# A change to a kernel

A Trainium2 kernel in raw Bass. Each change is traced through the code before it is run; then its result is given, and at the end why.

## The inputs

From the reference program:

~~~python
kernel_name = 'mk_adj_ffn_d2_adj_r2_ed9d74'
~~~

The reference program's inputs, by name, type and shape:

~~~text
x: float32 [16, 512, 128]
adj: float32 [16, 512, 512]
L0_gnn_W: float32 [128, 128]
L0_gnn_b: float32 [128]
L0_ffn_weight: float32 [128, 128]
L0_ffn_bias: float32 [128]
L1_gnn_w_se: float32 [3, 128]
L1_gnn_b_se: float32 [3]
L1_gnn_conv1_w: float32 [128, 128, 1]
L1_gnn_bn1_g: float32 [128]
L1_gnn_bn1_b: float32 [128]
L1_gnn_bn1_m: float32 [128]
L1_gnn_bn1_v: float32 [128]
L1_gnn_conv2_w: float32 [128, 128, 17]
L1_gnn_bn2_g: float32 [128]
L1_gnn_bn2_b: float32 [128]
L1_gnn_bn2_m: float32 [128]
L1_gnn_bn2_v: float32 [128]
L1_gnn_w_msg: float32 [128, 128]
L1_gnn_b_msg: float32 [128]
L1_gnn_w_ih: float32 [384, 256]
L1_gnn_b_ih: float32 [384]
L1_gnn_w_hh: float32 [384, 128]
L1_gnn_b_hh: float32 [384]
L1_ffn_ln_w: float32 [128]
L1_ffn_ln_b: float32 [128]
L1_ffn_W: float32 [128, 128]
L1_ffn_b: float32 [128]
~~~

## The kernel

This version passes the check below. Parts that the changes do not touch are left out, as marked.

~~~python
from contextlib import ExitStack
import concourse.bass as bass
from concourse import mybir
# ... lines 4 to 9 stand in the diff
P = 128
B, N, C = 16, 512, 128
NT = N // P
TAPS = 17
# ... lines 14 to 18 left out
ITERS = 30
STEP = 0.01
GT = 8
GROUPS = B * NT // GT
GN = GT * P
NSE = 3
# ... lines 25 to 38 stand in the diff
def settle(eng, passed):
    eng.sem_inc(passed, 1)
def tiles(ap):
    return ap.rearrange("p (t c) -> p t c", c=C)
def phases(ap):
    return ap.rearrange("p (m s) -> p s m", s=2)
def spread(col, n, width):
    return col.rearrange("p (t o) -> p t o", o=1).broadcast_to([P, n, width])
def build(nc, x, adj, w0, b0, wf, bf, w_se, b_se, conv1_w, bn1, conv2_w, bn2, w_msg, b_msg,
          w_ih, b_ih, w_hh, b_hh, ln_w, ln_b, w1, b1, out):
    with ExitStack() as ctx:
        def sb(name, shape, dt=F32):
            return ctx.enter_context(nc.sbuf_tensor(name, shape, dt))
        def sem(name):
            return ctx.enter_context(nc.semaphore(name))
# ... lines 54 to 67 stand in the diff
        def split(name, shape):
            return sba(name + "_h", shape, F32R), sba(name + "_l", shape, F32R)
        work = sba("work", [P, 20 * N])
        def piece(first, count):
            return work[:, first * N:(first + count) * N]
# ... lines 73 to 76 left out
        nat = tiles(work[:, 12 * N + C * TAPS:20 * N])
        N_W0, N_WF, N_W1, N_MSG, N_IH, N_HH, N_CONV1, N_SE = 0, 1, 2, 3, 4, 10, 13, 14
# ... lines 79 to 123 left out
        t_ring = [sb(f"t_ring{r}", [P, GN])[:] for r in range(2)]
        u_ring = [sb(f"u_ring{r}", [P, GN])[:] for r in range(2)]
        g_ring = [sb(f"g_ring{r}", [P, GN])[:] for r in range(4)]
        h_ring = [sb(f"h_ring{r}", [P, GN])[:] for r in range(4)]
        g_ring += [sb(f"g_ring{r}", [P, GN])[:] for r in range(4, GROUPS)]
        psum = ctx.enter_context(nc.psum_tensor("psum", [P, 8, N], F32))
# ... lines 130 to 136 stand in the diff
        s_const = sem("s_const")
        s_ident = sem("s_ident")
        s_fold = sem("s_fold")
# ... lines 140 to 143 left out
        s_wturn0 = sem("s_wturn0")
        s_wfull = sem("s_wfull")
        s_wturn = sem("s_wturn")
        s_whigh = sem("s_whigh")
        s_wlow = sem("s_wlow")
# ... lines 149 to 155 stand in the diff
        s_adjt_odd = sem("s_adjt_odd")
        s_deg = sem("s_deg")
        s_dinv = sem("s_dinv")
# ... lines 159 to 190 left out
        s_conv_pre = sem("s_conv_pre")
# ... lines 192 to 199 left out
        s_x_nmp_lo = sem("s_x_nmp_lo")
# ... lines 201 to 203 left out
        s_r = sem("s_r")
        s_z_ps = sem("s_z_ps")
        s_z = sem("s_z")
# ... lines 207 to 214 left out
        s_x3 = sem("s_x3")
        f_mm = sem("f_mm")
        f_tanh = sem("f_tanh")
        f_u = sem("f_u")
        f_silu = sem("f_silu")
# ... lines 220 to 228 stand in the diff
        f_half = sem("f_half")
        f_out_half = sem("f_out_half")
        s_store = sem("s_store")
# ... lines 232 to 257 left out
        FILLS = 8
        SUM_FILLS = 2
        sum_nat = [tiles(conv_pre[:]), tiles(n_act[:])]
        def embedding():
            at = 3 * C
# ... lines 263 to 277 left out
        def slots(eng, slot, first=EARLY, apart=1):
            for k in range(first, GROUPS):
                slot(0, k)
            for it in range(1, apart):
                for k in range(GROUPS):
                    slot(it, k)
            with eng.Fori(apart, ITERS) as it:
                for k in range(GROUPS):
                    slot(it, k)
            for k in range(GROUPS):
                slot(ITERS, k)
        def loaded(c, q):
            return (c + 2 - q) * 16
        def later(b):
# ... lines 292 to 301 stand in the diff
            if k >= lag:
                if isinstance(it, int) and it == ITERS:
                    return None
                return it, k - lag, it * GROUPS + (k - lag)
            if isinstance(it, int) and it == 0:
                return None
            return it - 1, k - lag + GROUPS, (it - 1) * GROUPS + (k - lag + GROUPS)
        @block.sync
        def _(sp):
# ... lines 311 to 318 left out
            for dst, src in ((nat[:, N_W0, :], w0), (nat[:, N_WF, :], wf),
                             (bcol[:, B0:B0 + 1], col(b0)), (bcol[:, BF:BF + 1], col(bf))):
                sp.dma_start(dst, src).then_inc(s_first, 16)
            for dst, src in weights:
                sp.dma_start(dst, src).then_inc(s_wload, 16)
            for row, v in ((lnw_row, ln_w), (lnb_row, ln_b), (bmsg_row, b_msg)):
                sp.dma_start(row[:], v.rearrange("(o c) -> o c", o=1).broadcast_to([P, C])).then_inc(s_small, 16)
# ... lines 326 to 332 left out
            for k in range(GROUPS - 1):
                sp.wait_ge(f_out, k + 1)
                sp.dma_start(out_dram[:, GT * k:GT * k + GT, :], y_all[:, GT * k:GT * k + GT, :]).then_inc(s_store, 16)
            for h in range(2):
                part = slice(B * NT - GT + NT * h, B * NT - GT + NT * h + NT)
                sp.wait_ge(f_out_half, h + 1)
                sp.dma_start(out_dram[:, part, :], y_all[:, part, :]).then_inc(s_store, 16)
            sp.wait_ge(s_store, 16 * (GROUPS + 1))
        @block.gpsimd
        def _(pool):
# ... lines 343 to 345 left out
            def vectors():
# ... lines 347 to 349 left out
                def link(ins):
                    count[0] += 1
                    ins.then_inc(s_chain, 1)
                    pool.wait_ge(s_chain, count[0])
# ... lines 354 to 358 left out
                pool.tensor_tensor(pair(SH1), pair(BE1), pair(U0), ALU.subtract)
                link(pool.tensor_tensor(pair(S0), pair(BR), pair(HR), ALU.add))
                pool.tensor_scalar(pair(RZB), pair(S0), 0.5, None, ALU.mult)
                pool.tensor_scalar(bcol[:, HNB:HNB + 1], bcol[:, HN:HN + 1], 0.5, None, ALU.mult).then_inc(s_vectors, 1)
            def rstd(w, n):
                pool.wait_ge(s_stat[w], n + 1)
                settle(pool, s_passed_pool)
                pool.tensor_scalar(ln_ve[:, w, :], ln_stat[:, w, :, 2], 1.0 / C, EPS, ALU.mult, ALU.add).then_inc(s_rs[w], 1)
                pool.wait_ge(s_rs[w], 2 * n + 1)
                pool.tensor_tensor(ln_rs[:, w, :], ln_ve[:, w, :], half_neg[:, 0:NT], ALU.pow).then_inc(s_rs[w], 1)
# ... lines 369 to 390 stand in the diff
                    pool.wait_ge(s_h1, 2 * b + 1)
                    if c is not None:
                        pool.wait_ge(s_xs, c + 1)
                    inner = slice(EDGE, EDGE + INNER)
                    odd = phases(h_full[:])[:, 1, inner]
                    for k in range(2):
                        even = phases(h_full[:, 2 * k:2 * k + 2 * (EDGE + INNER)])[:, 0, inner]
                        ins = pool.tensor_tensor(diff[:, k, inner], even, odd, ALU.subtract)
                    ins.then_inc(s_diff, 1)
                    pool.wait_ge(s_diff_hi, b + 1)
                    pool.tensor_tensor(diff_s[1][:, :, inner], diff[:, :, inner], diff_s[0][:, :, inner].bitcast(F32),
                                       ALU.subtract).then_inc(s_diff_lo, 1)
                    for w in range(2):
                        pool.wait_ge(s_emb_sg, 2 * b + w + 1)
                        pool.tensor_tensor(emb_f[w][0][:], emb_f[w][0][:], emb_f[w][1][:], ALU.mult).then_inc(s_emb_v, 1)
                if b is None and c is not None:
                    pool.wait_ge(s_wload, 16 * NWEIGHTS)
                    pool.wait_ge(s_xs, 1)
                    for k in range(SUM_FILLS):
                        even, odd = (conv2_nat[:, :, 8 * k + h:8 * k + h + 7:2].rearrange("p i t -> p t i") for h in range(2))
                        pool.tensor_tensor(sum_nat[k], even, odd, ALU.add).then_inc(s_sums, 1)
# ... lines 412 to 419 left out
                        pool.wait_ge(s_norm[1], c + 1)
                    edges(b, p, 0)
# ... lines 422 to 429 stand in the diff
                    rstd(2, c)
                if l1:
                    pool.wait_ge(s_x_conv, 2 * b + 2)
                    wait(pool, s_z_ps, b)
# ... lines 434 to 443 stand in the diff
                    pool.wait_ge(s_deg, 3 * d + 3)
                    wait(pool, s_x1, d)
                    pool.tensor_tensor(deg0[:, 2, :], deg0[:, 1, :], half_neg[:, 0:NT], ALU.pow).then_inc(s_dinv, 1)
# ... lines 447 to 453 stand in the diff
                for _ in range(count):
                    pe.matmul(bank[bk][:, 0:P], ident[:], ident[:], start=True, stop=True)
# ... lines 456 to 458 left out
            for j in range(2):
                m = pe.transpose(bank[CONV][:, C * j:C * j + C], nat[:, N_W0 + j, :], ident[:])
            m.then_inc(s_wturn0, 1)
            def spread_vectors():
                pe.wait_ge(s_folded1, 1)
                pe.matmul(bank[TURN_A][0:KB, 0:C], b1_cols, ident[:], start=True, stop=True)
                for j in range(8):
                    m = pe.matmul(bank[TURN_A][0:KD, 2 * (C + j):2 * (C + j) + 1],
                                  emb_row[:, j, :, :].rearrange("o q i -> o (q i)")[:, 0:KD],
                                  ident[0:1, 0:1], start=True, stop=True)
                m.then_inc(s_rows, 1)
# ... lines 470 to 480 stand in the diff
                            src = nat[:, k - TAPS + N_IH, :]
                        else:
                            src, rows = nat[0:NSE, N_SE, :], NSE
                        m = pe.transpose(bank[CONV + f % 4][:, C * i:C * i + rows], src, ident[0:rows, 0:rows])
                    m.then_inc(s_wturn, 1)
            def turn_sums():
                for k in range(SUM_FILLS):
                    pe.wait_ge(s_sums, k + 1)
                    if k == 0:
                        pe.wait_ge(s_wlow, FILLS - 1)
                    else:
                        pe.wait_ge(s_whigh, FILLS)
# ... lines 493 to 508 left out
            def tokens(dst, lhs, weight, done):
                for t in range(NT):
                    m = pe.matmul(dst[:, C * t:C * t + C], lhs[:, P * t:P * t + P], w_full[:, weight, :], start=True, stop=True)
                m.then_inc(done, 1)
# ... lines 513 to 523 left out
            def step(b, p, c, d):
# ... lines 525 to 672 left out
                if l1:
                    pe.wait_ge(s_x_nmp, b + 1)
                    pe.wait_ge(s_x_nmp_lo, b + 1)
# ... lines 676 to 680 left out
                    product(bank[TURN_A], w(IH + 4), x_c, stop=False)
                    product(bank[TURN_A], w(IH + 5), x_n, start=False).then_inc(s_gin_ps, 1)
# ... lines 683 to 727 stand in the diff
            act.wait_ge(s_wturn0, 1)
            act.activation(w_full[:, W0:W0 + 2, :], tiles(bank[CONV])[:, 0:2, :], ACT.Copy).then_inc(s_wfull, 1)
            def vec(c):
                return bcol[:, c:c + 1]
            def weights_high(first, last):
                for f in range(first, last):
                    act.wait_ge(s_wturn, f + 1)
                    n = min(4, NSPLIT - 4 * f)
                    ins = act.activation(wt[0][:, 4 * f:4 * f + n, :], tiles(bank[CONV + f % 4])[:, 0:n, :], ACT.Copy)
                    if f == FILLS - 2:
                        ins = act.activation(parts_se(0), embedding(), ACT.Copy)
                    ins.then_inc(s_whigh, 1)
                if last < FILLS - 1:
# ... lines 741 to 747 stand in the diff
                for k in range(SUM_FILLS):
                    act.wait_ge(s_wturn, FILLS + k + 1)
                    act.activation(wsum[0][:, 4 * k:4 * k + 4, :], tiles(bank[DIST_A + k]), ACT.Copy).then_inc(s_whigh, 1)
            def adjt_even(c, q, mt):
# ... lines 752 to 754 left out
                act.activation(adj_t[q][:, mt, :], bank[TURN_A], ACT.Copy).then_inc(s_adjt_even, 1)
# ... lines 756 to 759 left out
            def silu(j, s):
                act.wait_ge(f_u, s + 1)
                act.activation(g_ring[j], u_ring[j % 2], ACT.Silu).then_inc(f_silu, 1)
            def tanh(it, k):
                if isinstance(it, int) and it == 0:
                    act.wait_ge(s_norm[3], GT // NT * (k + 1))
                    src = y_all[:, GT * k:GT * k + GT, :].rearrange("p t c -> p (t c)")
                else:
                    act.wait_ge(f_mm, (it - 1) * GROUPS + k + 1)
# ... lines 769 to 795 stand in the diff
            def candidate(b):
                act.wait_ge(s_n_pre, b)
                wait(act, s_upd, b - 1)
                act.activation(n_act[:], n_pre, ACT.Tanh, bias=vec(BN_)).then_inc(s_n, 1)
            def step(b, p, c, d):
# ... lines 801 to 803 left out
                if l1:
                    act.wait_ge(s_conv1, b + 1)
                    wait(act, s_conv2, b)
                    act.activation(h_full[:, HALO:HALO + N], bank[CHAN], ACT.Relu, bias=vec(SH1), scale=vec(SC1)).then_inc(s_h1, 1)
                    act.activation(h_odd[0][:, EDGE + 1:EDGE + INNER], phases(bank[CHAN])[:, 1, :], ACT.Relu,
                                   bias=vec(SH1), scale=vec(SC1)).then_inc(s_h1, 1)
                    act.wait_ge(s_diff, b + 1)
                    act.activation(diff_s[0][:, :, EDGE:EDGE + INNER], diff[:, :, EDGE:EDGE + INNER], ACT.Copy).then_inc(s_diff_hi, 1)
                    act.wait_ge(s_emb, b + 1)
                    wait(act, s_emb_lo, b)
                    for m in range(2):
                        for k in range(2):
                            j = 4 * m + 2 * k
                            ins = act.activation(emb_f[m][k][:], bank[CHAN][0:KD, :], ACT.Identity,
                                                 bias=emb_vec[:, j + 1:j + 2], scale=emb_vec[:, j:j + 1])
                        ins.then_inc(s_emb_sg, 1)
                        if m == 0 and ends(b, B - 1):
                            candidate(b)
                if later(b) and not ends(b, B - 1):
                    candidate(b)
                if l0:
                    act.wait_ge(s_q, c + 1)
                    wait(act, s_ffn, c)
                    act.activation(xh_t[:], bank[TURN_B], ACT.Copy).then_inc(s_xt[0], 1)
# ... lines 828 to 839 stand in the diff
                        act.wait_ge(s_emb_v, 2 * b + m + 1)
                        act.activation(emb[:], emb_f[m][0][:], ACT.Copy).then_inc(s_emb_hi, 1)
# ... lines 842 to 844 left out
                    if ends(b, B - 1):
                        silu(0, 0)
                        silu(1, 1)
                    exp(b, 0)
                    exp(b, 1)
                if l0:
# ... lines 851 to 854 left out
                    act.activation(xh_t[:], bank[TURN_X], ACT.Copy, bias=1.0).then_inc(s_xt[1], 1)
# ... lines 856 to 862 left out
                if l1:
                    act.wait_ge(s_conv_pre, b + 1)
                    wait(act, s_z_ps, b)
                    act.activation(x_conv[0][:], conv_pre[:], ACT.Relu, bias=vec(SH2)).then_inc(s_x_conv, 1)
                    act.wait_ge(s_x_conv, 2 * b + 1)
                    act.activation(conv_pre[:], conv_pre[:], ACT.Relu, bias=vec(SH2)).then_inc(s_x_conv, 1)
# ... lines 869 to 904 left out
        def _(dve):
            count = [0]
            def link(ins):
                count[0] += 1
                ins.then_inc(s_fold, 1)
                dve.wait_ge(s_fold, count[0])
            def vec(c):
                return bcol[:, c:c + 1]
            dve.memset(half_neg[:], -0.5)
            dve.memset(f_stat[:], C * EPS)
            dve.memset(ident[:], 1.0).then_inc(s_const, 1)
# ... lines 916 to 924 left out
            for j, t, value in EMB_CONST:
                ins = dve.memset(emb_row[:, j, :, NSE * t:NSE * t + NSE], value)
            link(ins)
            dve.wait_ge(s_first, 16 * 4)
            first = nat[:, N_W0:N_W0 + 2, :]
            link(dve.tensor_reduce(bcol[:, T0:T0 + 2], first, AX_X, ALU.add))
            link(dve.tensor_tensor(bcol[:, U0:U0 + 2], bcol[:, B0:B0 + 2], bcol[:, T0:T0 + 2], ALU.subtract))
            link(dve.tensor_scalar(bcol[:, T0:T0 + 2], bcol[:, U0:U0 + 2], 1.0 / C, None, ALU.mult))
            dve.tensor_tensor(first, first, spread(bcol[:, T0:T0 + 2], 2, C), ALU.add).then_inc(s_folded0, 1)
            def fold():
                w1_nat = nat[:, N_W1, :]
                dve.wait_ge(s_small, 16 * NSMALL)
                dve.wait_ge(s_wload, 16 * NWEIGHTS)
                link(dve.tensor_tensor(tmp_w, w1_nat, lnb_row, ALU.mult))
                dve.tensor_tensor(w1_nat, w1_nat, lnw_row, ALU.mult)
                link(dve.tensor_reduce(vec(FB1), tmp_w, AX_X, ALU.add))
                link(dve.tensor_reduce(vec(B0), w1_nat, AX_X, ALU.add))
# ... lines 942 to 950 stand in the diff
                    ins = dve.tensor_scalar(emb_row[:, j, :, NSE * t:NSE * t + NSE],
                                            emb_bias.rearrange("o (q i) -> o q i", q=1).broadcast_to([1, 4, NSE]),
                                            scale, None, ALU.mult)
                ins.then_inc(s_folded1, 1)
            def weights_low(first, last):
                for f in range(first, last):
                    dve.wait_ge(s_whigh, f + 1)
                    n = min(4, NSPLIT - 4 * f)
                    ins = dve.tensor_tensor(wt[1][:, 4 * f:4 * f + n, :], tiles(bank[CONV + f % 4])[:, 0:n, :],
                                            wt[0][:, 4 * f:4 * f + n, :].bitcast(F32), ALU.subtract)
                    if f == FILLS - 2:
                        ins = dve.tensor_tensor(parts_se(1), embedding(), parts_se(0).bitcast(F32), ALU.subtract)
                    ins.then_inc(s_wlow, 1)
            def sums_low():
                for k in range(SUM_FILLS):
                    dve.wait_ge(s_whigh, FILLS + k + 1)
                    dve.tensor_tensor(wsum[1][:, 4 * k:4 * k + 4, :], tiles(bank[DIST_A + k]),
                                      wsum[0][:, 4 * k:4 * k + 4, :].bitcast(F32), ALU.subtract).then_inc(s_wlow, 1)
# ... lines 969 to 972 left out
            def ready():
                dve.wait_ge(s_whigh, FILLS)
                dve.wait_ge(s_wlow, FILLS - 1)
# ... lines 976 to 989 left out
            def stats(w, n):
                settle(dve, s_passed_dve)
                for t in range(0, NT, 2):
                    ins = dve.bn_stats(ln_stat[:, w, t:t + 2, :].rearrange("p t v -> p (t v)"),
                                       x_tok[:, bass.ds(n * NT + t, 2), :].rearrange("p t c -> p c t"))
                ins.then_inc(s_stat[w], 1)
            def degree_sums(d, p):
                dve.wait_ge(s_in[p], loaded(d, p))
                wait(dve, s_dinv, 2 * d)
                dve.tensor_reduce(deg[:], adj_in[p], AX_X, ALU.add).then_inc(s_deg, 1)
# ... lines 1000 to 1002 left out
            def degree_parts(d):
                dve.wait_ge(s_deg, 3 * d + 1)
                dve.tensor_scalar(deg0[:, 0, :], deg[:], 0.0, None, ALU.not_equal).then_inc(s_deg, 1)
                dve.scalar_tensor_tensor(out=deg0[:, 1, :], in0=deg[:], scalar=0.0, in1=deg[:],
                                         op0=ALU.is_equal, op1=ALU.add).then_inc(s_deg, 1)
            def norm(w, n):
# ... lines 1009 to 1016 left out
                for t in range(NT):
                    dst = xh[:, t:t + 1, :] if w < 3 else y_all[:, bass.ds(n * NT + t, 1), :]
                    ins = dve.tensor_scalar(dst, x_tok[:, bass.ds(n * NT + t, 1), :], ln_stat[:, w, t, 1:2],
                                            ln_rs[:, w, t:t + 1], ALU.subtract, ALU.mult)
                ins.then_inc(s_norm[w], 1)
            def adjt_odd(c, q, mt):
                dve.wait_ge(s_adj_turned, 4 * c + mt + 1)
                wait(dve, s_edge_p, 2 * (c - 1))
                dve.tensor_copy(adj_t[q][:, mt, :], bank[TURN_B]).then_inc(s_adjt_odd, 1)
# ... lines 1026 to 1047 stand in the diff
                dve.wait_ge(f_tanh, s + 1)
                wait(dve, f_silu, s - 1)
                if isinstance(it, int) and it == 0:
                    src = y_all[:, group, :].rearrange("p t c -> p (t c)")
                else:
                    src = y_ps[k % 2].rearrange("p h n -> p (h n)")
                dve.scalar_tensor_tensor(out=u_ring[k % 2], in0=t_ring[k % 2], scalar=STEP, in1=src,
                                         op0=ALU.mult, op1=ALU.add).then_inc(f_u, 1)
            def last_half(h):
                part = slice(B * NT - GT + NT * h, B * NT - GT + NT * h + NT)
                dve.tensor_tensor(y_all[:, part, :], x_tok[:, part, :],
                                  y_ps[(GROUPS - 1) % 2][:, h, :].rearrange("p (t c) -> p t c", c=C), ALU.add).then_inc(f_out_half, 1)
            def residual(k):
                group = slice(GT * k, GT * k + GT)
                if k == GROUPS - 1:
                    dve.wait_ge(f_half, 1)
                    last_half(0)
                    dve.wait_ge(f_mm, ITERS * GROUPS)
                    last_half(1)
                    return
# ... lines 1068 to 1092 stand in the diff
                dve.scalar_tensor_tensor(out=phases(conv_pre[:]), in0=bank[CONV].rearrange("p (s m) -> p s m", s=2),
                                         scalar=vec(SC2), in1=phases(conv_pre[:]), op0=ALU.mult,
                                         op1=ALU.add).then_inc(s_conv_pre, 1)
            def step(b, p, c, d):
# ... lines 1097 to 1099 left out
                if l0:
# ... lines 1101 to 1103 left out
                    dve.scalar_tensor_tensor(out=xs[:], in0=xh[:], scalar=1.0, in1=spread(dinv[:], NT, C),
                                             op0=ALU.add, op1=ALU.mult).then_inc(s_xs, 1)
# ... lines 1106 to 1111 left out
                if l1:
# ... lines 1113 to 1115 left out
                    dve.tensor_tensor(h_odd[1][:, inner], phases(h_full[:])[:, 1, inner], h_odd[0][:, inner].bitcast(F32),
                                      ALU.subtract).then_inc(s_h1_lo, 1)
                if l1:
                    dve.wait_ge(s_msg, b + 1)
                    wait(dve, s_nmp, b)
                    dve.tensor_tensor(msg_tok[:], tiles(bank[TOK]),
                                      bmsg_row[:].rearrange("p (o c) -> p o c", o=1).broadcast_to([P, NT, C]),
                                      ALU.add).then_inc(s_msg_pre, 1)
                if isinstance(b, int) and b == 0:
                    split_bias()
                if later(b):
                    dve.wait_ge(s_r, b)
                    dve.wait_ge(s_gh_n, b)
                    wait(dve, s_n, b - 1)
                    dve.scalar_tensor_tensor(out=n_pre, in0=gate_r, scalar=1.0, in1=gh_n,
                                             op0=ALU.add, op1=ALU.mult).then_inc(s_rh, 1)
                    dve.wait_ge(s_rh, b)
                    dve.wait_ge(s_gin_ps, b)
                    dve.tensor_tensor(n_pre, n_pre, bank[TURN_A], ALU.add).then_inc(s_n_pre, 1)
                    if ends(b, B):
                        norm(3, B - 2)
                    dve.wait_ge(s_n, b)
                    wait(dve, s_back, b - 1)
                    dve.tensor_tensor(upd[:], xc[q][:], n_act[:], ALU.subtract).then_inc(s_x_less_n, 1)
                    dve.wait_ge(s_x_less_n, b)
                    dve.wait_ge(s_z, b)
                    dve.scalar_tensor_tensor(out=upd[:], in0=gate_z, scalar=1.0, in1=upd[:],
                                             op0=ALU.add, op1=ALU.mult).then_inc(s_z_part, 1)
                    dve.wait_ge(s_z_part, b)
# ... lines 1145 to 1155 stand in the diff
                    wait(dve, s_x_conv_lo, b)
                    dve.scalar_tensor_tensor(out=phases(conv_pre[:]),
                                             in0=bank[TURN_X][:, 0:N // 2].rearrange("p (s m) -> p s m", s=1).broadcast_to([P, 2, N // 2]),
                                             scalar=vec(SC2), in1=phases(xc[p][:]), op0=ALU.mult,
                                             op1=ALU.add).then_inc(s_common_read, 1)
                if l0:
                    dve.wait_ge(s_agg, c + 1)
                    dve.tensor_tensor(agg_tok[:], tiles(bank[TOK]), spread(dinv[:], NT, C), ALU.mult).then_inc(s_agg_scaled, 1)
                    dve.wait_ge(s_agg_scaled, c + 1)
                    dve.scalar_tensor_tensor(out=x_graph(c), in0=agg_tok[:], scalar=0.0, in1=x_graph(c),
                                             op0=ALU.max, op1=ALU.add).then_inc(s_x1, 1)
# ... lines 1167 to 1170 left out
                if l1:
                    dve.wait_ge(s_emb_hi, 2 * b + 2)
                    for m, emb, first, last in ((0, emb_m, 2, 4), (1, emb_n, 1, 2), (1, emb_n, 3, 4)):
                        rows = slice(QUAD * first, min(QUAD * last, KD))
                        ins = dve.tensor_tensor(emb[rows, :], emb_f[m][0][rows, :], emb[rows, :].bitcast(F32), ALU.subtract)
                    ins.then_inc(s_emb_lo, 1)
                if later(b):
                    dve.wait_ge(s_back, b)
                    dve.tensor_tensor(x_graph(b - 1), x_graph(b - 1), tiles(bank[TURN_X]), ALU.add).then_inc(s_x3, 1)
# ... lines 1180 to 1186 left out
                if ends(b, B - 1):
                    dve.wait_ge(s_x3, b)
# ... lines 1189 to 1193 left out
                if later(b) and not ends(b, B - 1):
                    dve.wait_ge(s_x3, b)
# ... lines 1196 to 1198 left out
                if l0:
                    dve.wait_ge(s_ffn, c + 1)
                    dve.tensor_tensor(x_graph(c), x_graph(c), tiles(bank[TOK]), ALU.add).then_inc(s_x2, 1)
# ... lines 1202 to 1205 left out
                if l1 and not ends(b, B - 1):
                    conv_sum(b)
                if ends(b, B - 1):
# ... lines 1209 to 1223 stand in the diff
                    weights_low(6, 7)
                if d is not None:
                    adjt_odd(d, p, 3)
# ... lines 1227 to 1230 left out
                if l1:
                    dve.wait_ge(s_x_nmp, b + 1)
                    wait(dve, s_z_ps, b)
                    dve.tensor_tensor(x_nmp[1][:], bank[CHAN], x_nmp[0][:].bitcast(F32), ALU.subtract).then_inc(s_x_nmp_lo, 1)
                if ends(b, B - 2):
# ... lines 1236 to 1243 stand in the diff
                    dve.wait_ge(s_xt[2], c + 1)
                    dve.tensor_tensor(xc_s[1][:], xc[q][:], xc_s[0][:].bitcast(F32), ALU.subtract).then_inc(s_xl, 1)
                if d is not None:
# ... lines 1247 to 1251 left out
            slots(dve, slot)
# ... lines 1253 to 1277 left out
~~~

## The check

Each version is built for the chip and then run in the instruction-level simulator with its race detector on. The run must end, and the outputs must be finite and agree with the reference within bounds. A version can fail by a data race, a semaphore race, a deadlock, NaN or inf, wrong values, a read of memory that it has not written, or a refusal by the build. The simulator fills memory that was never written with NaN and refuses most reads of bytes that still belong to an earlier tile. The race detector takes semaphore waits and drains, with what follows from them, as order. Queue order serves between TensorE's matmuls and transposes, except in the row-tile case below; on another engine it does not order a compute instruction's write after an earlier compute instruction's read, whatever the distance. It also counts as data races, when nothing orders them, two engines on one PSUM bank and 32-partition quadrant, reads included; two matmuls from different row tiles of one tiling mode into one bank and quadrant; and two Pool instructions in which different Q7 cores both read or both write the same 16 partitions, the cores being counted from each operand's start partition. A wait on an engine's compute instruction covers its earlier compute instructions. Most reads of SBUF or PSUM bytes last written under another tensor's name are refused, padding included.

## Change 1, to the kernel above

~~~diff
--- before.py
+++ after.py
@@ -4,6 +4,7 @@
 F32 = mybir.dt.float32
 BF16 = mybir.dt.bfloat16
 F32R = mybir.dt.float32r
+I32 = mybir.dt.int32
 ALU = mybir.AluOpType
 ACT = mybir.ActivationFunctionType
 AX_X = mybir.AxisListType.X
@@ -25,14 +26,20 @@
 QUAD = 32
 KD = 3 * QUAD + 3 * NSE
 KB = 2 * QUAD + 1
-LAG_S = 2
-LAG_V = 3
-LAG_P = 4
-LAG_A = 5
+LAG_S = 1
+LAG_P = 5
 LAG_T = 6
-ACT_TILES = (1, 1, 1, 1, 1, 1, 1, 1)
-DVE_TILES = (2, 2, 2, 2, 2, 2, 2, 2)
+PAIR = 2 * GT
+LAG_ROOT = 3
+BY_POWER = 4
+LINKS = 7
 EARLY = 7
+SEED_SLOPE = -0.5
+SEED = 1593424000.0 - 2.0 ** 31
+SHARE_2 = 0.5 ** (1.0 / 3.0)
+SHARE_1 = (SHARE_2 / 2.0) ** (1.0 / 3.0)
+SHARE_0 = (SHARE_1 / 2.0) ** (1.0 / 3.0)
+LESS = [3.0 * share * share for share in (SHARE_0, SHARE_1, SHARE_2)]
 def wait(eng, sem, count):
     if not isinstance(count, int) or count > 0:
         eng.wait_ge(sem, count)
@@ -54,14 +61,14 @@
         x_tok = sb("x_tok", [P, B * NT, C])
         y_all = sb("y_all", [P, B * NT, C])
         w1_t = sb("w1_t", [P, C])
-        w1c_t = sb("w1c_t", [P, C])
         ident = sb("ident", [P, P])
         ones_bf = sb("ones_bf", [KB, P], BF16)
         bias1 = sb("bias1", [KB, NT, C], BF16)
         half_neg = sb("half_neg", [P, 8])
         f_stat = sb("f_stat", [P, 4, 2, GT, 3])
-        f_var = sb("f_var", [P, 2, GT])
-        f_rs = sb("f_rs", [P, 4, GT])
+        f_var = sb("f_var", [P, BY_POWER, GT])
+        f_rs = sb("f_rs", [P, 2, PAIR])
+        f_share = sb("f_share", [P, PAIR])
         phase_a = ctx.enter_context(ExitStack())
         def sba(name, shape, dt=F32):
             return phase_a.enter_context(nc.sbuf_tensor(name, shape, dt))
@@ -130,7 +137,10 @@
         bank = [psum[:, i, :] for i in range(8)]
         TURN_A, TURN_B, TURN_X, TOK, CONV, CHAN, DIST_A, DIST_B = range(8)
         y_ps = [psum[:, 2 * r:2 * r + 2, :] for r in range(2)]
-        g_ps = [psum[:, 4 + 2 * r:6 + 2 * r, :] for r in range(2)]
+        g_ps = [psum[:, 4 + r:6 + r, :] for r in range(2)]
+        root = psum[:, 7, 0:5 * PAIR].rearrange("p (w t) -> p w t", t=PAIR)
+        VAR = 2
+        GUESS = [(1, 3), (0, 4)]
         s_first = sem("s_first")
         s_small = sem("s_small")
         s_wload = sem("s_wload")
@@ -149,7 +159,6 @@
         s_rows = sem("s_rows")
         s_rows_read = sem("s_rows_read")
         s_ready = sem("s_ready")
-        s_ones = sem("s_ones")
         s_in = [sem(f"s_in{p}") for p in range(2)]
         s_adj_turned = sem("s_adj_turned")
         s_adjt_even = sem("s_adjt_even")
@@ -220,9 +229,9 @@
         f_bn = sem("f_bn")
         f_v = sem("f_v")
         f_pow = sem("f_pow")
+        f_link = sem("f_link")
+        f_root = sem("f_root")
         f_norm = sem("f_norm")
-        f_norm_act = sem("f_norm_act")
-        f_norm_dve = sem("f_norm_dve")
         f_turn = sem("f_turn")
         f_state = sem("f_state")
         f_out = sem("f_out")
@@ -292,10 +301,10 @@
             return b is not None and not (isinstance(b, int) and b == 0)
         def exists(b):
             return b is not None and not (isinstance(b, int) and b == B)
-        def dve_norms(it, j):
-            return it * sum(n > 0 for n in DVE_TILES) + sum(n > 0 for n in DVE_TILES[:j])
-        def act_norms(it, j):
-            return it * sum(ACT_TILES) + sum(ACT_TILES[:j])
+        def both(j):
+            return j // 2 % 2
+        def pairs(i, j):
+            return i * (GROUPS // 2) + j // 2 - BY_POWER // 2
         def ends(b, last):
             return isinstance(b, int) and b == last
         def earlier(it, k, lag):
@@ -369,22 +378,24 @@
             def edges(b, p, mt):
                 pool.wait_ge(s_exp, 4 * b + mt + 1)
                 pool.tensor_tensor(edge[:, mt, :], edge[:, mt, :], adj_t[p][:, mt, :], ALU.mult).then_inc(s_edge_p, 1)
-            def power(i, j, s):
-                pool.wait_ge(f_v, s + 1)
-                wait(pool, f_norm_act, act_norms(i, j + 1) - sum(ACT_TILES) // 2)
-                pool.tensor_tensor(f_rs[:, j % 4, :], f_var[:, j % 2, :], half_neg[:, 0:GT], ALU.pow).then_inc(f_pow, 1)
-            def scale(j, s):
-                pool.wait_ge(f_pow, s + 1)
+            def power(j):
+                pool.wait_ge(f_v, j + 1)
+                half = slice(GT * (j % 2), GT * (j % 2) + GT)
+                pool.tensor_tensor(f_rs[:, both(j), half], f_var[:, j, :], half_neg[:, 0:GT], ALU.pow).then_inc(f_pow, 1)
+            def scale(i, j, s):
+                if isinstance(i, int) and i == 0 and j < BY_POWER:
+                    pool.wait_ge(f_pow, j + 1)
+                else:
+                    pool.wait_ge(f_root, pairs(i, j) + 1)
                 wait(pool, f_turn, s - 3)
-                t = GT - ACT_TILES[j] - DVE_TILES[j]
-                pool.tensor_tensor(tiles(h_ring[j % 4])[:, 0:t, :], tiles(g_ring[j])[:, 0:t, :],
-                                   spread(f_rs[:, j % 4, 0:t], t, C), ALU.mult).then_inc(f_norm, 1)
+                for h in (j % 2, 1 - j % 2):
+                    at = GT * (j % 2) + NT * h
+                    pool.tensor_tensor(tiles(h_ring[j % 4])[:, NT * h:NT * h + NT, :], tiles(g_ring[j])[:, NT * h:NT * h + NT, :],
+                                       spread(f_rs[:, both(j), at:at + NT], NT, C), ALU.mult).then_inc(f_norm, 1)
             def slot(it, k):
                 before = earlier(it, k, LAG_P)
                 if before is not None:
-                    i, j, s = before
-                    power(i, j, s)
-                    scale(j, s)
+                    scale(*before)
             def step(b, p, c, d):
                 l1 = exists(b)
                 if l1:
@@ -422,8 +433,8 @@
                 if later(b) and not ends(b, B - 1):
                     rstd(3, b - 1)
                 if ends(b, B):
-                    power(0, 2, 2)
-                    scale(2, 2)
+                    power(2)
+                    power(3)
                 if l1:
                     edges(b, p, 2)
                 if c is not None:
@@ -434,10 +445,10 @@
                     pool.tensor_tensor(x_conv[1][:], conv_pre[:], x_conv[0][:].bitcast(F32), ALU.subtract).then_inc(s_x_conv_lo, 1)
                 if ends(b, B - 1):
                     rstd(3, b - 1)
-                    power(0, 0, 0)
-                    scale(0, 0)
-                    power(0, 1, 1)
-                    scale(1, 1)
+                    power(0)
+                    scale(0, 0, 0)
+                    power(1)
+                    scale(0, 1, 1)
                 if d is not None:
                     if b is not None:
                         rstd(0, d)
@@ -447,7 +458,7 @@
                     pool.wait_ge(s_dinv, 2 * d + 1)
                     pool.tensor_tensor(dinv[:], deg0[:, 2, :], deg0[:, 0, :], ALU.mult).then_inc(s_dinv, 1)
             steps(pool, step)
-            slots(pool, slot)
+            slots(pool, slot, EARLY, 2)
         @block.tensor
         def _(pe):
             def keep_awake(bk, count):
@@ -470,11 +481,11 @@
             def turn_weights(first, last):
                 for f in range(first, last):
                     wait(pe, s_wlow, f - 3)
-                    for i in range(4 if f < FILLS - 1 else 3):
+                    for i in range(4 if f < FILLS - 1 else 2):
                         k = 4 * f + i
                         rows = P
                         if f == FILLS - 1:
-                            src = nat[:, (N_W1, N_MSG, N_W0)[i], :]
+                            src = nat[:, (N_W1, N_MSG)[i], :]
                         elif k < TAPS:
                             src = conv2_nat[:, :, k]
                         elif k < NSPLIT:
@@ -683,45 +694,57 @@
                 if l1:
                     product(bank[DIST_B], w(IH + 3), x_n, start=False).then_inc(s_z_ps, 1)
             steps(pe, step)
+            def product_group(it, k):
+                s = (it - 1) * GROUPS + k
+                pe.wait_ge(f_state, s + 1)
+                for h in range(2):
+                    for t in range(NT):
+                        m = pe.matmul(y_ps[k % 2][:, h, C * t:C * t + C], y_all[:, GT * k + NT * h + t, :], w1_t[:],
+                                      start=False, stop=True, skip_group_check=True)
+                    if h == 0 and ends(it, ITERS) and k == GROUPS - 1:
+                        m.then_inc(f_half, 1)
+                m.then_inc(f_mm, 1)
+            def bias_free(it, k):
+                if ends(it, 0) or (ends(it, 1) and k == 0):
+                    pe.wait_ge(s_x3, B)
+                elif ends(it, ITERS) and k > 0:
+                    pe.wait_ge(f_out, k)
+                else:
+                    pe.wait_ge(f_u, it * GROUPS + k)
+            def bias(k, part):
+                h, c = part // 2, part % 2
+                pe.matmul(y_ps[(k + 1) % 2][:, h, 2 * C * c:2 * C * c + 2 * C], ones_bf[:],
+                          bias1[:, 0:2, :].rearrange("p t c -> p (t c)"),
+                          start=(c == 0), stop=False, skip_group_check=True)
             def slot(it, k):
-                if not (isinstance(it, int) and it == 0):
-                    s = (it - 1) * GROUPS + k
-                    pe.wait_ge(f_state, s + 1)
-                    if ends(it, 1) and k < 2:
-                        pe.wait_ge(s_x3, B)
-                    elif isinstance(it, int) and it == ITERS:
-                        if k >= 2:
-                            pe.wait_ge(f_out, k - 1)
-                        else:
-                            pe.wait_ge(f_u, ITERS * GROUPS - 1 + k)
-                    else:
-                        pe.wait_ge(f_u, s + GROUPS - 1)
-                    centred = GT - DVE_TILES[k]
-                    for h in range(2):
-                        biased = min(NT, centred - NT * h)
-                        pe.matmul(y_ps[k % 2][:, h, 0:C * biased], ones_bf[:],
-                                  bias1[:, 0:biased, :].rearrange("p t c -> p (t c)"),
-                                  start=True, stop=False, skip_group_check=True)
-                        for t in range(NT):
-                            m = pe.matmul(y_ps[k % 2][:, h, C * t:C * t + C], y_all[:, GT * k + NT * h + t, :],
-                                          w1_t[:] if t < biased else w1c_t[:], start=False, stop=True, skip_group_check=True)
-                        if h == 0 and ends(it, ITERS) and k == GROUPS - 1:
-                            m.then_inc(f_half, 1)
-                    m.then_inc(f_mm, 1)
+                if not ends(it, 0):
+                    product_group(it, k)
                 before = earlier(it, k, LAG_T)
+                ahead = not (ends(it, 0) and k < GROUPS - 1) and not (ends(it, ITERS) and k == GROUPS - 1)
                 if before is not None:
                     i, j, s = before
-                    pe.wait_ge(f_norm, s + 1)
-                    if ACT_TILES[j]:
-                        pe.wait_ge(f_norm_act, act_norms(i, j + 1))
-                    pe.wait_ge(f_norm_dve, dve_norms(i, j) + 1)
-                    wait(pe, f_state, s - 1)
-                    for t in range(GT):
-                        rows = P if t < GT - DVE_TILES[j] else P - 1
-                        m = pe.transpose(g_ps[j % 2][0:rows, t // NT, P * (t % NT):P * (t % NT) + P],
-                                         tiles(h_ring[j % 4])[:, t, 0:rows], ident[:])
+                    pe.wait_ge(f_norm, 2 * s + 1)
+                    if ends(i, 0) and j < 2:
+                        pe.wait_ge(*((s_conv_pre, B) if j == 0 else (s_r, B)))
+                    else:
+                        pe.wait_ge(f_state, s - 1)
+                for n in range(GT):
+                    if before is not None:
+                        if n == NT:
+                            pe.wait_ge(f_norm, 2 * s + 2)
+                            if ends(i, 0) and j == 0:
+                                pe.wait_ge(s_x_nmp_lo, B)
+                            else:
+                                pe.wait_ge(f_state, s)
+                        t = (n + NT * (j % 2)) % GT
+                        m = pe.transpose(g_ps[j % 2][:, t // NT, P * (t % NT):P * (t % NT) + P],
+                                         tiles(h_ring[j % 4])[:, t, :], ident[:])
+                    if ahead and n % 2 == 0:
+                        if n == 0:
+                            bias_free(it, k)
+                        bias(k, n // 2)
+                if before is not None:
                     m.then_inc(f_turn, 1)
-            pe.wait_ge(s_ones, 1)
             slots(pe, slot, LAG_T, 2)
         @block.scalar
         def _(act):
@@ -741,7 +764,6 @@
                     return
                 act.wait_ge(s_wturn, FILLS)
                 act.activation(w1_t[:], bank[CONV + (FILLS - 1) % 4][:, 0:C], ACT.Copy)
-                act.activation(w1c_t[:], bank[CONV + (FILLS - 1) % 4][:, 2 * C:3 * C], ACT.Copy)
                 act.activation(w_full[:, MSG, :], bank[CONV + (FILLS - 1) % 4][:, C:2 * C], ACT.Copy).then_inc(s_whigh, 1)
                 act.wait_ge(s_vectors, 1)
             def sums_high():
@@ -769,27 +791,16 @@
                     src = y_ps[k % 2].rearrange("p h n -> p (h n)")
                 wait(act, f_u, it * GROUPS + k - 1)
                 act.activation(t_ring[k % 2], src, ACT.Tanh).then_inc(f_tanh, 1)
-            def scale(j, s):
-                act.wait_ge(f_pow, s + 1)
-                wait(act, f_turn, s - 3)
-                first = GT - ACT_TILES[j] - DVE_TILES[j]
-                for t in range(first, first + ACT_TILES[j]):
-                    ins = act.activation(tiles(h_ring[j % 4])[:, t, :], tiles(g_ring[j])[:, t, :], ACT.Copy,
-                                         scale=f_rs[:, j % 4, t:t + 1])
-                ins.then_inc(f_norm_act, 1)
             def state(j, s):
                 act.wait_ge(f_turn, s + 1)
                 act.activation(y_all[:, GT * j:GT * j + GT, :].rearrange("p t c -> p (t c)"),
                                g_ps[j % 2].rearrange("p h n -> p (h n)"), ACT.Copy).then_inc(f_state, 1)
             def slot(it, k):
+                if not ends(it, ITERS):
+                    tanh(it, k)
                 before = earlier(it, k, LAG_S)
                 if before is not None:
                     silu(*before[1:])
-                if not (isinstance(it, int) and it == ITERS):
-                    tanh(it, k)
-                before = earlier(it, k, LAG_A)
-                if before is not None:
-                    scale(*before[1:])
                 before = earlier(it, k, LAG_T)
                 if before is not None:
                     state(*before[1:])
@@ -828,12 +839,11 @@
                 if ends(b, B):
                     tanh(0, 4)
                     silu(3, 3)
-                    scale(0, 0)
                     tanh(0, 5)
                     state(0, 0)
                     silu(4, 4)
-                    scale(1, 1)
                     tanh(0, 6)
+                    silu(5, 5)
                 if l1:
                     wait(act, s_dist, 4 * b)
                     for m, emb in enumerate((emb_m, emb_n)):
@@ -942,9 +952,6 @@
                 dve.tensor_tensor(vec(FB1), vec(FB1), vec(B1), ALU.add)
                 link(dve.tensor_scalar(vec(BF), vec(B0), -1.0 / C, None, ALU.mult))
                 link(dve.tensor_scalar(w1_nat, w1_nat, vec(BF), float(C) ** 0.5, ALU.add, ALU.mult))
-                dve.wait_ge(s_wturn0, 1)
-                link(dve.tensor_scalar(nat[:, N_W0, :], w1_nat, w1_nat[:, C - 1:C], None, ALU.subtract))
-                dve.tensor_copy(nat[:, N_W0, C - 1:C], vec(FB1))
                 for r in range(3):
                     dve.tensor_copy(b1_cols[:, 32 * r:32 * r + 1], vec(FB1))
                 for j, t, scale in EMB_BIAS:
@@ -1026,22 +1033,16 @@
             def edges(b, p, mt):
                 dve.wait_ge(s_exp, 4 * b + mt + 1)
                 dve.tensor_tensor(edge[:, mt, :], edge[:, mt, :], adj_t[p][:, mt, :], ALU.mult).then_inc(s_edge_v, 1)
-            def scale(j, s):
-                dve.wait_ge(f_pow, s + 1)
-                wait(dve, f_turn, s - 3)
-                for t in range(GT - DVE_TILES[j], GT):
-                    ins = dve.tensor_scalar(tiles(h_ring[j % 4])[:, t, :], tiles(g_ring[j])[:, t, :],
-                                            f_stat[:, j % 4, 0, t, 1:2], f_rs[:, j % 4, t:t + 1],
-                                            ALU.subtract, ALU.mult)
-                ins.then_inc(f_norm_dve, 1)
+            def statistics_of(j, s, q):
+                if q == 0:
+                    dve.wait_ge(f_silu, s + 1)
+                two = g_ring[j][:, 2 * C * q:2 * C * q + 2 * C].rearrange("p (o c) -> p c o", o=2)
+                ins = dve.bn_stats(f_stat[:, j % 4, 0, 2 * q:2 * q + 2, :].rearrange("p t w -> p (t w)"), two)
+                if q == GT // 2 - 1:
+                    ins.then_inc(f_bn, 1)
             def statistics(j, s):
-                dve.wait_ge(f_silu, s + 1)
-                wait(dve, f_v, s - 3)
-                wait(dve, f_norm_dve, s - 3)
                 for q in range(GT // 2):
-                    both = g_ring[j][:, 2 * C * q:2 * C * q + 2 * C].rearrange("p (o c) -> p c o", o=2)
-                    ins = dve.bn_stats(f_stat[:, j % 4, 0, 2 * q:2 * q + 2, :].rearrange("p t w -> p (t w)"), both)
-                ins.then_inc(f_bn, 1)
+                    statistics_of(j, s, q)
             def scaled_sum(it, k):
                 group = slice(GT * k, GT * k + GT)
                 s = it * GROUPS + k
@@ -1068,25 +1069,64 @@
                 dve.wait_ge(f_mm, (ITERS - 1) * GROUPS + k + 1)
                 dve.tensor_tensor(y_all[:, group, :], x_tok[:, group, :],
                                   y_ps[k % 2].rearrange("p h (t c) -> p (h t) c", c=C), ALU.add).then_inc(f_out, 1)
-            def variance(j, s):
-                dve.wait_ge(f_bn, s + 1)
-                wait(dve, f_pow, s - 1)
+            def variance(j):
+                dve.wait_ge(f_bn, j + 1)
                 squares = f_stat[:, j % 4, :, :, 2].rearrange("p o t -> p t o")
-                dve.tensor_reduce(f_var[:, j % 2, :], squares, AX_X, ALU.add).then_inc(f_v, 1)
+                dve.tensor_reduce(f_var[:, j, :], squares, AX_X, ALU.add).then_inc(f_v, 1)
+            def twice(v):
+                return v.rearrange("p (w t) -> p w t", w=1).broadcast_to([P, 2, PAIR])
+            def guess(n):
+                return root[:, GUESS[n][0]:GUESS[n][1] + 1:GUESS[n][1] - GUESS[n][0], :]
+            def share(n, done):
+                rows = root[:, GUESS[n][0]:GUESS[n][1] + 1:VAR - GUESS[n][0], :].rearrange("p w t -> p t w")
+                dve.wait_ge(f_link, done)
+                dve.tensor_reduce(f_share[:], rows, AX_X, ALU.mult).then_inc(f_link, 1)
+            def better(n, less, done):
+                dve.wait_ge(f_link, done)
+                dve.scalar_tensor_tensor(out=guess(1 - n), in0=twice(f_share[:]), scalar=less,
+                                         in1=twice(root[:, GUESS[n][0], :]), op0=ALU.subtract, op1=ALU.mult).then_inc(f_link, 1)
+            def root_link(n, i, j, s):
+                done = LINKS * pairs(i, j) + n
+                if n == 0:
+                    dve.wait_ge(f_bn, s + 2)
+                    if ends(i, 0) and j == BY_POWER:
+                        dve.wait_ge(s_z, B)
+                    squares = f_stat[:, j % 4:j % 4 + 2, :, :, 2].rearrange("p g o t -> p g t o")
+                    dve.tensor_reduce(root[:, VAR, :].rearrange("p (g t) -> p g t", t=GT), squares, AX_X, ALU.add).then_inc(f_link, 1)
+                elif n == 1:
+                    dve.wait_ge(f_link, done)
+                    dve.tensor_scalar(guess(0).bitcast(I32), twice(root[:, VAR, :]).bitcast(I32), SEED_SLOPE, SEED,
+                                      ALU.mult, ALU.add).then_inc(f_link, 1)
+                elif n == 2:
+                    share(0, done)
+                elif n == 3:
+                    better(0, LESS[0], done)
+                elif n == 4:
+                    share(1, done)
+                elif n == 5:
+                    better(1, LESS[1], done)
+                elif n == 6:
+                    share(0, done)
+                else:
+                    dve.wait_ge(f_link, done)
+                    dve.wait_ge(f_norm, 2 * s - 4)
+                    dve.scalar_tensor_tensor(out=f_rs[:, both(j), :], in0=f_share[:], scalar=LESS[2],
+                                             in1=root[:, GUESS[0][0], :], op0=ALU.subtract, op1=ALU.mult).then_inc(f_root, 1)
             def slot(it, k):
-                before = earlier(it, k, LAG_A)
-                if before is not None:
-                    scale(*before[1:])
-                before = earlier(it, k, LAG_S)
-                if before is not None:
-                    statistics(*before[1:])
-                if isinstance(it, int) and it == ITERS:
+                if ends(it, ITERS):
                     residual(k)
                 else:
                     scaled_sum(it, k)
-                before = earlier(it, k, LAG_V)
-                if before is not None:
-                    variance(*before[1:])
+                older = earlier(it, k, LAG_ROOT + (k + 1) % 2)
+                first, last = (0, 5) if k % 2 else (5, LINKS + 1)
+                if older is not None and first < last:
+                    root_link(first, *older)
+                before = earlier(it, k, LAG_S)
+                for q in range(GT // 2):
+                    if before is not None:
+                        statistics_of(*before[1:], q)
+                    if older is not None and first + 1 + q < last:
+                        root_link(first + 1 + q, *older)
             def conv_sum(b):
                 dve.wait_ge(s_conv2, b + 1)
                 dve.wait_ge(s_common_read, b + 1)
@@ -1145,11 +1185,6 @@
                     dve.scalar_tensor_tensor(out=upd[:], in0=upd[:], scalar=0.5, in1=n_act[:],
                                              op0=ALU.mult, op1=ALU.add).then_inc(s_upd, 1)
                 if ends(b, B):
-                    for r in range(2):
-                        ins = dve.memset(g_ps[r][3 * QUAD:P, 1, C * (NT - DVE_TILES[r]):], 1.0)
-                    ins.then_inc(s_ones, 1)
-                    scale(0, 0)
-                    scale(1, 1)
                     scaled_sum(0, 4)
                 if l1:
                     dve.wait_ge(s_common, b + 1)
@@ -1209,15 +1244,16 @@
                     statistics(1, 1)
                     scaled_sum(0, 2)
                 if ends(b, B):
-                    variance(2, 2)
+                    variance(2)
                     statistics(3, 3)
                 if later(b) and not ends(b, B - 1):
                     norm(3, b - 1)
                 if ends(b, B):
                     scaled_sum(0, 5)
-                    variance(3, 3)
+                    variance(3)
                     statistics(4, 4)
                     scaled_sum(0, 6)
+                    statistics(5, 5)
                 if l0 and b is None:
                     weights_low(4, 6)
                     norm(2, c)
@@ -1236,8 +1272,8 @@
                     scaled_sum(0, 0)
                     scaled_sum(0, 1)
                 if ends(b, B - 1):
-                    variance(0, 0)
-                    variance(1, 1)
+                    variance(0)
+                    variance(1)
                     scaled_sum(0, 3)
                     statistics(2, 2)
                 if l0:
~~~

### Trace

1. The hunks in order.
 - Constants: I32, LAG_S=1, LAG_P=5, seeds and LESS; GROUPS is 8.
 - Buffers: `w1c_t` goes, `f_var` has 4 rows, `f_rs` is [P,2,16], `f_share` is new.
 - PSUM: `g_ps[0]` is banks 4,5, `g_ps[1]` is banks 5,6, `root` is 80 fp32 of bank 7.
 - Semaphores: `s_ones`, `f_norm_act`, `f_norm_dve` go; `f_link`, `f_root` come.
 - Helpers: `both`, `pairs`.
 - Pool: `power` only for groups 0..3, `scale` for all tiles in two halves.
 - PE: one weight transpose fewer; bias matmuls run one group ahead; transposes in two halves.
 - ACT: `scale` goes, tanh precedes silu, `silu(5,5)` is early.
 - DVE: fold loses the `N_W0` writes, `scale` goes, `root_link` comes, the memset goes, `statistics(5,5)` is early.

2. Space. `w1c_t` frees 512 bytes per partition; `f_var` adds 64 and `f_share` 64. The total shrinks.

3. Removed weight path. Item 2 of the last fill and its reader into `w1c_t` both go; `w1_t` still takes columns 0:C and MSG C:2C. The removed `dve.wait_ge(s_wturn0, 1)` guarded only writes to `nat[:, N_W0]`, which go too. Every tile now uses centred `w1_t`, so no mean subtraction is missing.

4. Does `root_link` run once per pair, in order? Odd k takes lag 3 and links 0..4; even k takes lag 4 and links 5..7. Slot (0,7): j=4, pairs=0. Slot (1,0): (0,4), links 5..7. Slot (1,1): (0,6), pairs=1. A middle trip, (it,5): j=2, pairs 4it-1. Last: (30,0) finishes pair (29,4), (30,1) starts and (30,2) finishes (29,6). Seven `f_link` increments per pair agree with `LINKS * pairs(i, j) + n`.

5. Is the arithmetic right? `guess(0)` is rows 1,3; `share(0)` multiplies rows 1,2,3, which is v·y². `guess(1)` is rows 0,4; `share(1)` takes 0,2,4. With a guess scaled by c, (v g² − 3c²)·g gives −2c³ times the Newton step. So the chain needs c2³=−0.5, c1=+SHARE_1, c0=−SHARE_0. The −2^31 in SEED sets the sign bit, hence a negative start. SHARE_0≈0.716 lowers 1597463007 by about 4.04 million, near 1593424000. Three steps from a few percent reach fp32 accuracy. The int32 result lies between about −1.2e9 and −5.5e8, in range; the Trainium skill says integers are converted to fp32, and that rounding is harmless.

6. Operand rules. The skill's PSUM page allows VectorE at most one PSUM tensor input. `better` has `f_share` (SBUF) and `root`; link 7 the same; the others have one tensor input. The outputs are 4-byte. No page names a limit on `tensor_reduce` with mult or on the bitcast of a broadcast view; a small doubt remains.

7. Do `root`, `f_share` and `f_stat` race on DVE itself? Link 7 reads row 1 and `f_share` and raises only `f_root`. The next link 1 waits for link 0, issued later, and a wait covers earlier instructions. `f_stat[0:2]` is read by link 0 at (0,7) after `f_bn` 6. Statistics 6 rewrites `f_stat[2]`: `variance(3)` waited `f_bn` 4, raised after `variance(2)`. Statistics 7 rewrites `f_stat[3]`: the `f_bn` 6 wait covers `variance(3)`. In the steady state statistics j follow the reading link 0 of j−4 by a slot or more, and link 1's wait lies between. The removed waits are thus replaced.

8. `f_rs` reuse. Link 7 waits `f_norm >= 2 * s - 4`; at s=4 that is 4, the four halves of groups 0 and 1. Pool reads under `f_root` pairs+1: group (0,4) needs 1, raised at (1,0). Pool's apart=2 keeps i an int through it=1, so (0,3) at slot (1,0) takes the `f_pow` branch with 4, which `power(3)` reaches.

9. Halves and banks. For odd j Pool does half 1 first and PE starts at t=4; both agree. The first half writes bank 4 or 6, last read by state s−2, under `f_state` s−1. The second half writes bank 5, read by state s−1, under `f_state` s. So is shared bank 5 ever written while ACT copies from it? The wait before n=4 says no. At the start, group 0 waits `s_conv_pre` B for CONV and `s_x_nmp_lo` B for CHAN, group 1 `s_r` B for DIST_A, and link 0 `s_z` B for DIST_B. Whether another reader of those banks comes later lies in left-out gate lines; the printed lines show none.

10. Bias ahead. Slot (it,k) writes `y_ps[(k+1)%2]`, last read for group (it,k−1), under `f_u` it·8+k. Slots (0,7) and (1,0) wait `s_x3` B, freeing banks 0..3. In iteration 30 `f_out` k covers residual k−1; at k=7 `ahead` is false. In each bank c=0 has start true and clears the bits, c=1 overwrites 256 columns where bits are clear, and the products add. Transposes between them go to banks 4..6. K=65 and K=128 do not introduce distinct smaller row tiles.

11. Could slots deadlock? ACT: tanh s needs product s, first in PE slot s; silu s−1 needs `f_u` s. DVE sum s needs tanh s and silu s−2. PE's bias needs `f_u` s, from sum s−1. Transposes of s−6 need Pool scale of s−6 at slot s−1, which needs link 7 no later than DVE slot s−2. State s−6 feeds product two slots later. No cycle. In step B, `state(0,0)` follows `tanh(0,5)`; `silu(5,5)` needs sum 5, after `norm(3,15)`; Pool issues `rstd(3,15)` before `power(2)` and `power(3)`, so that closes.

12. Rings. `g_ring[j]` is rewritten by silu s after `f_u`, which follows tanh, product, state and transpose of s−8, hence its scale and statistics. `h_ring` keeps `f_turn` s−3. Early, Pool now writes all 8 tiles of `h_ring[0]` and `h_ring[1]` in step B−1, where before it wrote 5; the bytes beneath belong to left-out layout. `silu(5,5)` follows sum 5, issued after `norm(3,15)`, so the final `s_x3` precedes it.

13. Forecast. No fault follows from the printed lines. The riskiest new access is the write of shared bank 5 by alternating groups, closed by `pe.wait_ge(f_state, s)` before the second half. What remains open is left-out overlay and bank use around step B−1, and builder acceptance of the new reduce. The version is expected to pass.

Verdict before the run: it passes the check (chance of passing: 77 in 100).

### Result

The version passed the check. It also gave the right result on a Trainium2 chip.

## Why change 1 passed

A near version failed with a data race:

~~~text
RaceCondition: Single-core race (core 0)
READ(f_rs) without proper synchronization with prior op WRITE(f_rs) which is Pool instruction #312, but this READ is only synchronized with Pool instructions through #311.
Prior Instruction I-524 :  PL TensorTensor wait:S[f_v]>=4 out=[dt.float32@f_rs_set+24:[[32, 128], [1, 8]]] in=[dt.float32@f_var_set+24:[[32, 128], [1, 8]], dt.float32@half_neg_set:[[8, 128], [1, 8]]] op=AluOpType.pow  update:S[f_pow]++1
[cut]
~~~

From that version to this one:

~~~diff
--- before.py
+++ after.py
@@ -459,5 +459,5 @@
                     pool.tensor_tensor(dinv[:], deg0[:, 2, :], deg0[:, 0, :], ALU.mult).then_inc(s_dinv, 1)
             steps(pool, step)
-            slots(pool, slot)
+            slots(pool, slot, EARLY, 2)
         @block.tensor
         def _(pe):
~~~

The easiest place to break was Pool's first trip past the peeled slots. In `scale`, the `f_pow` branch is chosen only by `isinstance(i, int) and i == 0 and j < BY_POWER`. Slot (1,0) handles group 3 of iteration 0. With `slots(pool, slot)` the loop would start at 1, so `i` would be the loop expression `it - 1`, worth 0 but not a Python int. The other branch then waits `f_root >= pairs(i, j) + 1`, which is 0·4 + 1 − 2 + 1 = 0, already met.

The near version shows exactly that. The write in its message is Pool's pow with `wait:S[f_v]>=4` at `f_rs_set+24`. That is `power(3)`: `both(3)` is 1, so 16, plus 8 for its half. The reader was synchronised only through #311, likely `power(2)`, covered by the earlier wait `f_pow >= 3` for group 2. The reader itself is cut off; it is likely the `scale` of group 3.

`slots(pool, slot, EARLY, 2)` unrolls iteration 1, so `i` is the int 0 and the wait is `f_pow >= 4`. From the loop's start at 2, group 3 waits `f_root >= 4`, the fourth pair's increment. The rule that two Pool instructions need a wait here is the checker's, given by the message.

The trace in hindsight. The forecast was right. Step 8 decided it: "Pool's apart=2 keeps i an int through it=1", so group 3 takes the `f_pow` branch with 4. It did not work out that the other branch would ask for 0, which is what the near run exposes.



The result settles the doubts of steps 6 and 13 over the reduce with mult and the bitcast view: build and simulator took them, and the chip run was right. Steps 9 and 12 rested on left-out lines about the early use of banks 4 to 7 and the bytes under `h_ring`; the simulator reported no race there.

To carry over. When a peeled schedule picks its semaphore by testing whether an index is a Python int, evaluate the first real loop trip: an expression worth 0 can take the other branch, and its wait count may come out as 0.
